# A change to a kernel

A Trainium2 kernel in raw Bass. Each change is traced through the code before it is run; then its result is given, and at the end why.

## The inputs

From the reference program:

~~~python
kernel_name = 'mk_decoder_postln_d1_seqx_r8_5c6ec9'
~~~

The reference program's inputs, by name, type and shape:

~~~text
x: float32 [16, 64, 256]
ctx_1024: float32 [16, 64, 128]
L0_attn_Wq: float32 [256, 256]
L0_attn_Wk: float32 [256, 256]
L0_attn_Wv: float32 [256, 256]
L0_attn_Wo: float32 [256, 256]
L0_attn_Wbeta: float32 [256, 16]
L0_attn_ln_w: float32 [16, 16]
L0_attn_ln_b: float32 [16, 16]
L0_attn_Wg1: float32 [256, 16]
L0_attn_Wg2: float32 [16, 256]
L0_attn_norm_w: float32 [256]
L0_xattn_Wq: float32 [256, 2048]
L0_xattn_Wk: float32 [128, 2048]
L0_xattn_Wv: float32 [128, 2048]
L0_xattn_Wo: float32 [2048, 256]
L0_xattn_gq: float32 [128]
L0_xattn_gk: float32 [128]
L0_ffn_w_gate_up: float32 [1408, 256]
L0_ffn_w_down: float32 [256, 704]
~~~

## The kernel

This version passes the check below. Parts that the changes do not touch are left out, as marked.

~~~python
from contextlib import ExitStack
import concourse.bass as bass
from concourse import mybir
F32 = mybir.dt.float32
BF16 = mybir.dt.bfloat16
ALU = mybir.AluOpType
ACT = mybir.ActivationFunctionType
AX = mybir.AxisListType
P = 128
B, T, D = 16, 64, 256
H, DH, C = 16, 16, 16
NCH = T // C
KT = D // P
XH, XD, CD = 16, 128, 128
FF = 704
NT = B * T // P
CW = KT * B * C
G = KT * B
# ... lines 19 to 24 left out
BANK = 512
GW = 2 * C + 32
NKU = 2 * XH
def decoder_block(nc, x, ctx_in, Wq, Wk, Wv, Wo, Wbeta, ln_w, ln_b, Wg1, Wg2, norm_w,
                  XWq, XWk, XWv, XWo, gq, gk, w1_in, w2_in, out):
    stack = ExitStack()
    with stack:
# ... lines 32 to 49 left out
        mask_h = place("mask_h", 32)
        tri = place("tri", C)
# ... lines 52 to 74 left out
        xt = place("xt", KT * B * T)
# ... lines 76 to 81 left out
        ak = place("ak", G * (C + 32), over="ctx2")
        ttt_at = cursor[0]
        kq = place("kq", NCH * G * 2 * C)
        xn = place("xn", NT * D, over="kq")
        xwk = place("xwk", XH * XD)
        ctxt = place("ctxt", B * T)
        krow = place("krow", BANK, over="ctxt")
        pR = place("pR", NCH * CW)
        onehot = place("onehot", 64)
        kinv = place("kinv", P)
        qbR = place("qbR", NCH * CW)
        sgR = place("sgR", NCH * CW)
# ... lines 94 to 97 left out
        kR = place("kR", NCH * CW)
        tmp1 = place("tmp1", NCH * CW, over="ogt")
        wk, wq, wv = (place(n, KT * D) for n in ("wk", "wq", "wv"))
        wbeta = place("wbeta", KT * H)
        wbg = place("wbg", KT * P)
        wg1 = place("wg1", KT * DH)
        wg2 = place("wg2", D)
        bgt = place("bgt", B * T)
        ss = place("ss", NCH * G)
# ... lines 107 to 111 left out
        khR, sq, gwx, xh = (place(n, w) for n, w in (("khR", CW), ("sq", CW), ("gwx", 2 * CW), ("xh", CW)))
        gw, gx = gwx[:, 0:CW], gwx[:, CW:2 * CW]
        dd = place("dd", CW, over="khR")
        uR = place("uR", CW, over="sq")
        us_ = place("us_", CW, over="gwx")
        ub = place("ub", 2 * CW)
        st = place("st", 2 * CW)
        sup = place("sup", CW)
# ... lines 120 to 122 left out
        qhR, osq, oR = (place(n, CW) for n in ("qhR", "osq", "oR"))
        ovs, osd, ors = (place(n, G) for n in ("ovs", "osd", "ors"))
        cursor[0] = max(cursor[0], prelim_end)
        kb = place("kb", 2 * CW)
        wsc = place("wsc", 16)
        winv = place("winv", 16)
        ksq0, ksq1 = (place(n, BANK) for n in ("ksq0", "ksq1"))
        cursor[0] = at_of["ors"] + G
        ksq2 = place("ksq2", BANK)
        assert cursor[0] <= at_of["kb"]
# ... lines 133 to 151 left out
        qsq = place("qsq", 2 * BANK)
# ... lines 153 to 159 left out
        for n, at in enumerate((at_of["pR"], at_of["qbR"], at_of["sgR"], at_of["pR"] + KT * BANK)):
            cursor[0] = at
            xwq.append(place("xwq%d" % n, KT * BANK))
        cursor[0] = at_of["qbR"] + KT * BANK
        us = place("us", FF)
        assert cursor[0] <= at_of["sgR"]
        cursor[0] = at_of["sgR"] + KT * BANK
# ... lines 167 to 170 left out
        ps = stack.enter_context(nc.psum_tensor("ps", [P, 8 * BANK], F32))
        def bank(n, w=BANK, at=0):
            return ps[:, n * BANK + at:n * BANK + at + w]
# ... lines 174 to 176 left out
        def sem(name):
            if name not in sems:
                sems[name] = stack.enter_context(nc.semaphore(name))
            return sems[name]
        def groups(ap, w):
            return ap.rearrange("p (g w) -> p g w", w=w)
# ... lines 183 to 190 left out
        def mask_of(h):
            return mask_h[:, h * C:h * C + 1]
        kq_g = kq[:, :].rearrange("p (g t s) -> p t g s", t=2, s=C)
        EARLY = (slice(0, 2), slice(2, NT))
        def of_tiles(t, w, part):
            n = CW // KT // NT // w
            return t[:, 0:KT * NT * n * w].rearrange("p (a g w) -> p a g w", a=KT, w=w)[:, :, part.start * n:part.stop * n]
        def sums_of(t, part):
            return t[:, 0:G].rearrange("p (a g) -> p a g", a=KT)[:, :, 2 * part.start:2 * part.stop]
        def unit_of(n):
            return n % 2, n // 4 * 2 + n % 4 // 2
        jobs = []
# ... lines 203 to 220 stand in the diff
            job("s1", n, by="act")
        for n in range(4):
            job("w1t", n, by="act")
        for n in range(8):
            job("mvo", n, by="act")
        job("s2", 0, by="act")
        for n in range(2):
            job("w2t", n, by="act")
        index_of = {(k, key): n for n, (k, key, _) in enumerate(jobs)}
        def emptied_by(n):
            by = jobs[n][2]
            return sem("prep_" + by), sum(1 for j in jobs[:n + 1] if j[2] == by)
# ... lines 233 to 243 left out
        def turn_emptied(kind, i, n=0):
            at = turn_of[(kind, i, n)]
            by = turns[at][3]
            return sem("turn_" + by), sum(1 for t in turns[:at + 1] if t[3] == by)
# ... lines 248 to 251 left out
            tps += [("pt", i - 1, 0), ("pt", i - 1, 1)] * prev
            tps += [("qsum", i, 0)] * (cur and i != 1)
            tps += [("xqt", i - 2, 0)] * last2
            tps += [("qsum", i, 1), ("qss", i, 0)] * cur
            tps += [("x1t", i + 1, 0)] * nxt
        tp_of = {t: n for n, t in enumerate(tps)}
        block = stack.enter_context(nc.Block())
        @block.sync
        def _(sp):
            def load(dst, src, name):
                sp.dma_start(dst, src).then_inc(sem("ld_" + name), 16)
            def load_x():
                flat = x.rearrange("b t d -> (b t) d")
# ... lines 265 to 271 stand in the diff
            for t, v in ((wR, ln_w.rearrange("h e -> (h e)")), (bR, ln_b.rearrange("h e -> (h e)"))):
                for j in range(4):
                    src = v.rearrange("(o a j w) -> o j a w", o=1, j=4, w=32)[:, j]
                    load(t[32 * j:32 * j + 32, :].rearrange("p (a w) -> p a w", w=32), src.broadcast_to([32, KT, 32]), "vec")
            load(w2n[:, :].rearrange("p (k n) -> p k n", n=FF), w2_in.rearrange("(k p) n -> p k n", p=P), "w2")
            for half in range(2):
                load(ctx2[half * T:(half + 1) * T, :].rearrange("p (b c) -> p b c", c=CD), ctx_in.rearrange("b s c -> s b c"), "ctx")
            load(xwv[:, :], XWv, "xwv")
            load(xwo[:, :].rearrange("p (h n) -> p h n", n=D), XWo.rearrange("(h p) n -> p h n", p=XD), "xwo")
            load(xwk[:, :], XWk, "xwk")
            load(gks[:, 0:1], gk.rearrange("(p o) -> p o", o=1), "gain")
            for k in range(KT):
                load(nwc[:, k:k + 1], norm_w.rearrange("(k p o) -> k p o", p=P, o=1)[k], "nw")
            load(gqs[:, 0:1], gq.rearrange("(p o) -> p o", o=1), "gain")
            load(wo[:, :].rearrange("p (k n) -> p k n", k=KT), Wo.rearrange("(k p) n -> p k n", p=P), "wo")
# ... lines 287 to 305 left out
            def load_xwq(qn):
                load(xwq[qn][:, :].rearrange("p (k n) -> p k n", k=KT),
                     XWq[:, qn * BANK:(qn + 1) * BANK].rearrange("(k p) n -> p k n", p=P), "xwq%d" % qn)
            sp.wait_ge(sem("mg_done"), 2 * 2)
            load_xwq(0)
            load_x()
# ... lines 312 to 321 left out
            for half in range(2):
                load(ctx2[half * T:(half + 1) * T, :].rearrange("p (b c) -> p b c", c=CD), ctx_in.rearrange("b s c -> s b c"), "ctx")
# ... lines 324 to 334 left out
            sp.wait_ge(sem("stored1"), 16 * (NT // 2))
        @block.tensor
        def _(pe):
            mm = nc.tensor.matmul
            def wait(pair):
                pe.wait_ge(*pair)
            def open_job(kind, *key):
                n = index_of[(kind, key)]
                if n >= 8:
                    wait(emptied_by(n - 8))
                return n % 8
            def done(ins):
# ... lines 347 to 371 stand in the diff
                for k in range(KT):
# ... lines 373 to 384 stand in the diff
                for t in range(8):
# ... lines 386 to 391 stand in the diff
                for t in range(4):
                    h = n * 4 + t
                    last = nc.tensor.transpose(bank(bk, P, t * P), xwv[:, h * XD:(h + 1) * XD], ident[:, :])
                done(last)
            pe.wait_ge(sem("diag_ready"), 1)
            for n in range(3):
                bk = open_job("s1", n)
                w = min(BANK, NW1 * P - n * BANK)
                last = mm(bank(bk, w), ones[:, :], diag[:, n * BANK:n * BANK + w], start=True, stop=True)
                done(last)
            pe.wait_ge(sem("w1q_ready"), 1)
            for n in range(4):
                k, part = n // 2, n % 2
                bk = open_job("w1t", n)
# ... lines 406 to 409 left out
                done(last)
            pe.wait_ge(sem("ld_xwo"), 16)
            wait(emptied_by(index_of[("xwvt", (3,))]))
            for n in range(8):
                bk = open_job("mvo", n)
                for t in range(2):
                    h = n * 2 + t
                    last = mm(bank(bk, D, t * D), xwvt[:, h * CD:(h + 1) * CD], xwo[:, h * D:(h + 1) * D], start=True, stop=True)
                done(last)
            wait(emptied_by(index_of[("s1", (2,))]))
            pe.wait_ge(sem("diag_ready"), 2)
            bk = open_job("s2", 0)
            done(mm(bank(bk, D), ones[:, :], diag[:, 0:D], start=True, stop=True))
            pe.wait_ge(sem("w2q_ready"), 1)
            for n in range(2):
                bk = open_job("w2t", n)
# ... lines 426 to 432 left out
                done(last)
            def warm(bk, n):
                for _ in range(n):
                    mm(bank(bk), ident_b[:, :], w1t[:, 0:BANK], start=True, stop=True)
            def key_sum(n):
# ... lines 438 to 441 left out
                mm(bank(5)[rows, :], onehot[:, at:at + 32], ksq[n % 4][:, :], start=h < 2, stop=h >= XH - 2).then_inc(sem("k_summed"), 1)
            def key_unit(n):
                if n == 0:
                    pe.wait_ge(sem("ld_xwk"), 16)
                if n < NKU:
# ... lines 447 to 449 left out
                    mm(bank(6 + n % 2), xwk[:, h * XD:(h + 1) * XD], ctxt[:, half * BANK:(half + 1) * BANK], start=True, stop=True)\
# ... lines 451 to 458 left out
            def scores_ttt(c, h):
# ... lines 460 to 463 left out
                for g, j, part in tiles(h):
                    col = ((c * G + g) * 2 + 1) * C
                    last = mm(ps[part, 4 * BANK + g * C:4 * BANK + (g + 1) * C], kb[part, g * 32:(g + 1) * 32],
                              kq[part, col:col + C], start=True, stop=True)
                last.then_inc(sem("a_done"), 1)
            def state_products(c, h):
                pe.wait_ge(sem("s_ready"), 2 * (c - 1) + h + 1)
                for g, j, part in tiles(h):
                    col = (c * G + g) * 2 * C
                    last = mm(ps[part, g * GW:g * GW + 2 * C], st[part, g * 32:(g + 1) * 32],
                              kq[part, col:col + 2 * C], start=g % (BANK // GW) == 0, stop=False, skip_group_check=True)
                last.then_inc(sem("kh_done"), 1)
            def own_terms(c, h):
# ... lines 477 to 479 left out
                w = C + 32 if c < NCH - 1 else C
                for g, j, part in tiles(h):
                    last = mm(ps[part, g * GW + C:g * GW + C + w], ub[part, g * 32:(g + 1) * 32],
                              ak[part, g * (C + 32):g * (C + 32) + w],
                              start=c == 0 and g % (BANK // GW) == 0, stop=True, skip_group_check=True)
                last.then_inc(sem("mg_done"), 1)
            wait(emptied_by(max(n for n in range(len(jobs)) if n % 8 == 4)))
            scores_ttt(0, 0)
            scores_ttt(0, 1)
            for by in ("act", "dve"):
                pe.wait_ge(sem("prep_" + by), sum(1 for j in jobs if j[2] == by))
# ... lines 491 to 525 left out
            def open_turn(kind, i, n=0):
                at = turn_of[(kind, i, n)]
                if at >= 2:
                    wait(turn_emptied(*turns[at - 2][:3]))
# ... lines 530 to 586 left out
            def context_sum(i, n):
# ... lines 588 to 595 left out
                turn_done(mm(bank(bk), ctx2[rows, b * CD:(b + 1) * CD],
                             pt[rows, :].rearrange("p (h q) -> p h q", q=P)[:, :, b2 * T:(b2 + 1) * T], start=True, stop=True))
            def attention_out(i, heads):
                for h in heads:
                    if h == 0:
                        wait(turn_emptied("cp", i, 3))
                        open_turn("y", i)
                    last = mm(bank(6 + turn_of[("y", i, 0)] % 2, D), cxp[:, h * P:(h + 1) * P], mvo[:, h * D:(h + 1) * D],
# ... lines 604 to 613 left out
            def gate_up(i, pieces):
                pe.wait_ge(sem("tp_evac"), tp_of[("xqt", i, 0)] + 1)
                for n in pieces:
                    bk = open_turn("gu", i, n)
                    col = (n % 2) * FF + (n // 2) * FP
                    for k in range(KT):
                        last = mm(bank(bk, FP), xqt[:, k * P:(k + 1) * P], w1t[:, k * 2 * FF + col:k * 2 * FF + col + FP],
# ... lines 621 to 630 left out
            def ffn_down(i):
                pe.wait_ge(sem("tp_evac"), tp_of[("hqt", i, 0)] + 1)
                bk = open_turn("down", i)
                for k in range(NK2):
                    w = P if k < NK2 - 1 else FFL
                    last = mm(bank(bk, D), hqt[0:w, k * P:(k + 1) * P], w2t[0:w, k * D:(k + 1) * D], start=k == 0, stop=k == NK2 - 1)
                turn_done(last)
            def ttt_out(i):
                pe.wait_ge(sem("o_feat"), NCH if i < 2 else NCH + 1)
                bk = open_turn("wo", i)
                for k in range(KT):
                    last = mm(bank(bk, D), ogt[:, k * B * T + i * P:k * B * T + (i + 1) * P], wo[:, k * D:(k + 1) * D],
                              start=k == 0, stop=k == KT - 1)
                turn_done(last)
            def x1_transpose(i):
                pe.wait_ge(sem("x1_ready"), i + 1)
                bk = open_tp("x1t", i, 0)
                for k in range(KT):
                    last = nc.tensor.transpose(bank(bk, P, k * P), xn[:, i * D + k * P:i * D + (k + 1) * P], ident[:, :])
# ... lines 650 to 699 left out
                    square_sums(i, 1)
                if last2:
                    gate_up(i - 2, range(2, 4))
                if cur:
                    scores(i, range(8, XH))
                    sums_by_token(i)
                if prev:
                    attention_out(i - 1, range(0, 8))
                if nxt:
                    x1_transpose(i + 1)
                if prev:
                    attention_out(i - 1, range(8, XH))
# ... lines 712 to 717 stand in the diff
            def emptied(ins):
                ins.then_inc(sem("prep_act"), 1)
            def job_at(kind, *key):
                n = index_of[(kind, key)]
# ... lines 722 to 732 stand in the diff
                    o = kq[:, :].rearrange("p (c a b t s) -> p c a t b s", c=NCH, a=KT, b=B, t=2)
                    for c in range(2):
                        ins = A(o[:, half * 2 + c, hh, 1], bank(bk, CW // 2, c * (CW // 2)).rearrange("p (b s) -> p b s", s=C), ACT.Silu)
                    emptied(ins)
            act.wait_ge(sem("k_sumsq"), 1)
            act.wait_ge(sem("consts"), 2)
            A(sd[:, :], ss[:, :], ACT.Sqrt, bias=eps_t[:, 0:1], scale=1.0).then_inc(sem("k_root"), 1)
            def chunk_halves(t, hh, half):
                return t[:, half * 2 * CW:(half + 1) * 2 * CW].rearrange("p (c a w) -> p c a w", c=2, a=KT)[:, :, hh]
            act.wait_ge(sem("k_sumsq"), 1)
            for half in range(2):
                bk = job_at("beta", half)
                A(bgt[:, half * BANK:(half + 1) * BANK], bank(bk), ACT.Copy).then_inc(sem("bg_copied"), 1)
# ... lines 746 to 759 stand in the diff
            for n in range(3):
                bk = job_at("s1", n)
                w = min(BANK, NW1 * P - n * BANK)
                emptied(A(s1[:, n * BANK:n * BANK + w], bank(bk, w), ACT.Copy))
            for n in range(4):
                bk = job_at("w1t", n)
                k, part = n // 2, n % 2
                lo, hi = (0, 6) if part == 0 else (6, NW1)
                emptied(A(w1t[:, (k * NW1 + lo) * P:(k * NW1 + hi) * P], bank(bk).bitcast(BF16)[:, 0:(hi - lo) * P], ACT.Copy))
            def k_blocks(c):
                if c >= 1:
                    act.wait_ge(sem("a_done"), 2 * c)
                    act.wait_ge(sem("kbr_ready"), c)
                for h in range(2):
                    A(kb[:, :].rearrange("p (g h s) -> p h g s", h=2, s=C)[:, h], kq_g[:, 0, c * G:(c + 1) * G],
                      ACT.Copy, scale=mask_of(h)).then_inc(sem("kb_ready"), 1)
            act.wait_ge(sem("masks"), 2)
            act.wait_ge(sem("k_feat"), 1)
            k_blocks(0)
            for n in range(8):
                bk = job_at("mvo", n)
                emptied(A(mvo[:, n * BANK:(n + 1) * BANK], bank(bk), ACT.Copy))
            bk = job_at("s2", 0)
            emptied(A(s2[:, :], bank(bk, D), ACT.Copy))
            bk = job_at("w2t", 0)
            emptied(A(w2t[:, 0:3 * D], bank(bk).bitcast(BF16)[:, 0:3 * D], ACT.Copy))
            bk = job_at("w2t", 1)
            A(w2t[:, 3 * D:5 * D], bank(bk).bitcast(BF16)[:, 0:2 * D], ACT.Copy)
            emptied(A(w2t[0:FFL, 5 * D:6 * D], bank(bk)[0:FFL, :].bitcast(BF16)[:, 2 * D:3 * D], ACT.Copy))
# ... lines 789 to 791 left out
            for k in range(KT):
                A(wo[:, k * D:(k + 1) * D], wo[:, k * D:(k + 1) * D], ACT.Copy, scale=nwc[:, k:k + 1]).then_inc(sem("wo_scaled"), 1)
            A(gks[:, 1:2], gks[:, 0:1], ACT.Copy, scale=gqs[:, 0:1]).then_inc(sem("gains"), 1)
            act.wait_ge(sem("gains"), 1)
            act.wait_ge(sem("consts"), 2)
            def key_unit(n):
                if n < NKU:
# ... lines 799 to 804 left out
                    A(o, bank(6 + n % 2).rearrange("p (i t) -> p i t", t=P), ACT.Copy, scale=gks[:, 1:2]).then_inc(sem("key_emptied"), 1)
# ... lines 806 to 808 left out
            def root_of(src, dst, ready, n, done):
                act.wait_ge(sem(ready), n)
                A(dst, src, ACT.Sqrt, bias=eps_t[:, 0:1], scale=1.0 / DH).then_inc(sem(done), 1)
# ... lines 812 to 822 left out
            def last_root(n):
                part = EARLY[n // 2]
                act.wait_ge(sem("last_sums"), n + 1)
                A(sums_of(sdc, part), sums_of(vs, part), ACT.Sqrt, bias=eps_t[:, 0:1], scale=1.0 / DH).then_inc(sem("last_sd"), 1)
# ... lines 827 to 860 left out
            def turn(kind, i, n=0):
                at = turn_of[(kind, i, n)]
# ... lines 863 to 866 left out
            def q_copy(i, qn):
# ... lines 868 to 871 left out
                A(qt[:, qn * BANK:(qn + 1) * BANK], bank(n % 2), ACT.Copy).then_inc(sem("q_copied"), 1)
            def q_square(i, qn):
# ... lines 874 to 877 left out
                A(qsq[:, (n % 2) * BANK:(n % 2 + 1) * BANK], bank(n % 2), ACT.Square).then_inc(sem("q_squared"), 1)
# ... lines 879 to 881 left out
            def tp_out(kind, i, n=0):
                at = tp_of[(kind, i, n)]
                src = bank(2 + at % 2)
                act.wait_ge(sem("tp_done"), at + 1)
                if kind == "qsum":
                    ins = A(qsum[:, n * P:(n + 1) * P], src[:, 0:P], ACT.Copy)
                elif kind == "qss":
                    if i >= 1:
                        act.wait_ge(sem("rq_ready"), i)
                        ins = A(qraw_ss[:, :], src[:, 0:XH], ACT.Copy)
                    else:
                        ins = A(qraw_ss[:, :], src[:, 0:XH], ACT.Sqrt, bias=eps_t[:, 1:2], scale=1.0 / XD)
                elif kind == "pt":
                    ins = A(pt[:, n * BANK:(n + 1) * BANK], src, ACT.Copy)
                elif kind == "xqt":
                    ins = A(xqt[:, :], src.bitcast(BF16)[:, 0:KT * P], ACT.Copy)
                elif kind == "hqt":
                    o = src.bitcast(BF16)
                    A(hqt[:, 0:(NK2 - 1) * P], o[:, 0:(NK2 - 1) * P], ACT.Copy)
                    ins = A(hqt[0:FFL, (NK2 - 1) * P:NK2 * P], o[0:FFL, (NK2 - 1) * P:NK2 * P], ACT.Copy)
                else:
                    if i >= 2:
                        act.wait_ge(sem("q_done"), 4 * (i - 2) + 4)
                    ins = A(x1t[:, (i % 2) * D:(i % 2 + 1) * D], src[:, 0:D], ACT.Copy)
                ins.then_inc(sem("tp_evac"), 1)
            def context_out(i, n):
# ... lines 908 to 912 left out
                freed(A(o, bank(bk).rearrange("p (h q) -> p h q", q=T), ACT.Copy))
# ... lines 914 to 969 left out
        def _(dve):
# ... lines 971 to 978 left out
            def step(ins):
                need(mark(ins))
            def emptied(ins):
                ins.then_inc(sem("prep_dve"), 1)
            def job_at(kind, *key):
                n = index_of[(kind, key)]
                dve.wait_ge(sem("job_done"), n + 1)
                return n % 8
            ffn_weights = {"w1": (w1n, NW1, D, w1q, slice(0, NW1)), "w2": (w2n, KT, FF, w2q, slice(NW1, NW1 + KT))}
            def weights_scale(name):
                src, n, w, q, at = ffn_weights[name]
                dve.wait_ge(sem("ld_" + name), 16)
                step(V.tensor_reduce(winv[:, at], groups(src[:, 0:n * w], w), AX.X, ALU.max, apply_absolute_value=True))
                step(V.tensor_scalar(wsc[:, at], winv[:, at], 1.0 / 127.0, Q_EPS, ALU.mult, ALU.max))
                V.reciprocal(winv[:, at], wsc[:, at]).then_inc(sem(name + "_scale"), 1)
            def weights_rounded(name):
# ... lines 995 to 1000 stand in the diff
                o = wbg[:, k * P:(k + 1) * P].rearrange("p (m r a) -> p m r a", r=DH // KT, a=KT)
                V.tensor_copy(o, wbeta[:, k * H:(k + 1) * H].rearrange("p (a m o) -> p m o a", a=KT, o=1)
# ... lines 1003 to 1026 stand in the diff
                for half in range(2):
                    bk = job_at("v", hh, half)
                    emptied(V.transpose(row_major(pR, hh, half), bank(bk).rearrange("p (c w) -> p c w", c=2)))
            dve.wait_ge(sem("k_root"), 1)
            step(V.reciprocal(ss[:, :], sd[:, :]))
            V.tensor_tensor(groups(kR[:, :], DH), groups(kR[:, :], DH), spread(ss[:, :], NCH * G, DH), ALU.mult)\
                .then_inc(sem("k_rows"), 1)
            dve.wait_ge(sem("k_rows"), 1)
            V.transpose(kq_g[:, 0], kR[:, :]).then_inc(sem("k_feat"), 1)
            dve.wait_ge(sem("prep_act"), emptied_by(index_of[("beta", (1,))])[1])
            V.transpose(sgR[:, 0:B * T], tmp1[:, 0:B * T]).then_inc(sem("tmp_free"), 1)
            dve.wait_ge(sem("tmp_free"), 1)
            step(V.tensor_scalar(negeta[:, :].rearrange("p (c a m) -> p c a m", c=NCH, a=KT),
                                 sgR[:, 0:B * T].rearrange("p (c m d) -> p c d m", c=NCH, d=DH)[:, :, 0:KT], -2.0, None, ALU.mult))
            weights_rounded("w1")
            dve.wait_ge(sem("prep_dve"), sum(1 for j in jobs if j[2] == "dve"))
            V.tensor_tensor(pR[:, :], kR[:, :], pR[:, :], ALU.subtract).then_inc(sem("kv_rows"), 1)
            weights_scale("w2")
            dve.wait_ge(sem("prep_act"), emptied_by(index_of[("q", (1, 1))])[1])
            V.transpose(qbR[:, :], kq_g[:, 1]).then_inc(sem("q_rows"), 1)
            dve.wait_ge(sem("prep_act"), emptied_by(index_of[("gate", (1, 1))])[1])
            V.transpose(sgR[:, :], tmp1[:, :]).then_inc(sem("g_rows"), 1)
            weights_rounded("w2")
            ak_g = groups(ak[:, :], C + 32)
            def kb_rows(c):
                dve.wait_ge(sem("kb_ready"), 2 * (c + 1))
                if c == 0:
                    dve.wait_ge(sem("job_done"), index_of[("ctxt", (1,))] + 1)
                if c >= 1:
                    dve.wait_ge(sem("mg_done"), 2 * c)
                V.transpose(ak_g[:, :, C:C + 32], groups(kb[:, :], 32)).then_inc(sem("kbr_ready"), 1)
            def a_masked(c):
                dve.wait_ge(sem("a_done"), 2 * (c + 1))
                m = tri[:, :].rearrange("p (o s) -> p o s", o=1).broadcast_to([P, G, C])
                V.tensor_tensor(ak_g[:, :, 0:C], groups(bank(4), C), m, ALU.mult).then_inc(sem("at_ready"), 1)
            def half_bank(h, lo, hi):
                return ps[:, h * B * GW:(h + 1) * B * GW].rearrange("p (g w) -> p g w", w=GW)[:, :, lo:hi]
            def half_of(t, h, w):
                return groups(t[:, h * B * w:(h + 1) * B * w], w)
            def half(t, h, w=CW // 2):
# ... lines 1067 to 1069 left out
            def gw_of(h):
                return gwx[:, h * CW:h * CW + CW // 2]
            def gx_of(h):
                return gwx[:, h * CW + CW // 2:(h + 1) * CW]
# ... lines 1074 to 1077 left out
            def p_of(c, h):
                return pR[:, c * CW + h * CW // 2:c * CW + (h + 1) * CW // 2]
            def ne_of(c, h):
                return negeta[:, c * G + h * B:c * G + (h + 1) * B]
            def kh_rows(c, h):
                dve.wait_ge(sem("kh_done"), 2 * (c - 1) + h + 1)
                return mark(V.transpose(half_of(khR, h, C), half_bank(h, 0, C)))
            def kh_square(h):
                return mark(V.tensor_tensor(half(sq, h), half(khR, h), half(khR, h), ALU.mult))
            def kh_sums(h):
                V.tensor_reduce(half(vs, h, B), groups(half(sq, h), DH), AX.X, ALU.add).then_inc(sem("vs_ready"), 1)
# ... lines 1089 to 1091 left out
            def x_hat(h):
                return mark(V.tensor_tensor(groups(half(xh, h), DH), groups(half(khR, h), DH), spread(half(rs, h, B), B, DH), ALU.mult))
            def gw_scaled(h):
                return mark(V.tensor_tensor(groups(gw_of(h), 32), groups(half(xh, h), 32), half_feature(w2R, h), ALU.mult))
            def gw_shifted(c, h):
                dve.wait_ge(sem("p_rows"), c + 1)
                return mark(V.tensor_tensor(gw_of(h), gw_of(h), p_of(c, h), ALU.add))
# ... lines 1099 to 1102 left out
            def both_sums(h):
                return mark(V.tensor_reduce(m12[:, h * G:(h + 1) * G], groups(gwx[:, h * CW:(h + 1) * CW], DH), AX.X, ALU.add))
            def centred(c, h, g):
                return mark(V.scalar_tensor_tensor(out=groups(half(dd, h), DH), in0=spread(m1_of(h), B, DH), scalar=-1.0 / DH,
                                                   in1=groups(g, DH), op0=ALU.mult, op1=ALU.add))
            def along_x(h):
                return mark(V.tensor_tensor(groups(gx_of(h), DH), groups(half(xh, h), DH), spread(m2_of(h), B, DH), ALU.mult))
            def across_x(h):
                return mark(V.scalar_tensor_tensor(out=half(dd, h), in0=gx_of(h), scalar=-1.0 / DH, in1=half(dd, h),
                                                   op0=ALU.mult, op1=ALU.add))
            def u_rows(h):
                return mark(V.tensor_tensor(groups(half(uR, h), DH), groups(half(dd, h), DH), spread(half(rn, h, B), B, DH), ALU.mult))
            def u_swap(h):
                V.stream_shuffle(half(us_, h), half(uR, h), [(n + C) % 32 for n in range(32)]).then_inc(sem("u_swapped"), 1)
            def ub_part(h, m, odd):
                o = half(ub, h, CW).rearrange("p (m o h e) -> p o h m e", o=2, h=2, e=DH)[:, odd, m]
                src = half(uR if m == odd else us_, h).rearrange("p (m h e) -> p h m e", h=2, e=DH)[:, m]
# ... lines 1120 to 1128 left out
            def qh_rows(c, h):
                dve.wait_ge(sem("mg_done"), 2 * c + h + 1)
                V.transpose(half_of(qhR, h, C), half_bank(h, C, 2 * C)).then_inc(sem("qh_read"), 1)
            def state_turned(c, h):
                own = slice(h * CW, (h + 1) * CW)
                if c == 0:
                    V.transpose(groups(st[:, own], 32), half_bank(h, 2 * C, GW)).then_inc(sem("s_ready"), 1)
                    return 0
                return mark(V.transpose(groups(sup[:, :], 32), half_bank(h, 2 * C, GW)))
            def state_added(c, h):
                own = slice(h * CW, (h + 1) * CW)
                if c >= 1:
                    V.tensor_tensor(st[:, own], st[:, own], sup[:, :], ALU.add).then_inc(sem("s_ready"), 1)
            def output_sums(n):
                dve.wait_ge(sem("o_squared"), n)
                V.tensor_reduce(ovs[:, :], groups(osq[:, :], DH), AX.X, ALU.add).then_inc(sem("ovs_ready"), 1)
# ... lines 1145 to 1147 left out
            def out_normed():
                return mark(V.tensor_tensor(groups(oR[:, :], DH), groups(qhR[:, :], DH), spread(ors[:, :], G, DH), ALU.mult))
# ... lines 1150 to 1152 left out
            def out_biased(c):
                V.tensor_tensor(oR[:, :], oR[:, :], qbR[:, c * CW:(c + 1) * CW], ALU.add).then_inc(sem("og_ready"), 1)
# ... lines 1155 to 1282 left out
            def last_square(src, n):
                part = EARLY[n // 2]
                x = of_tiles(src, DH, part)
                step(V.tensor_tensor(of_tiles(xh, DH, part), x, x, ALU.mult))
                V.tensor_reduce(sums_of(vs, part), of_tiles(xh, DH, part), AX.X, ALU.add).then_inc(sem("last_sums"), 1)
            def last_scale(src, n):
                part = EARLY[n // 2]
                dve.wait_ge(sem("last_sd"), n + 1)
                step(V.reciprocal(sums_of(rs, part), sums_of(sdc, part)))
                r = sums_of(rs, part)
                r = r.rearrange("p a (g o) -> p a g o", o=1).broadcast_to([P, KT, r.shape[2], DH])
                step(V.tensor_tensor(of_tiles(sup, DH, part), of_tiles(src, DH, part), r, ALU.mult))
            def last_gate(n):
                part, own = EARLY[n // 2], slice((NCH - 1) * CW, NCH * CW)
                o = of_tiles(sup, 32, part)
                dve.wait_ge(sem("out_terms"), 2 * NCH)
                step(V.tensor_tensor(o, o, of_tiles(sgR[:, own], 32, part), ALU.mult))
                step(V.tensor_tensor(o, o, of_tiles(qbR[:, own], 32, part), ALU.add))
# ... lines 1301 to 1316 left out
            def turn(kind, i, n=0):
                at = turn_of[(kind, i, n)]
                dve.wait_ge(sem("turn_done"), at + 1)
                return 6 + at % 2
            def freed(ins, kind, i, n=0):
                ins.then_inc(sem("turn_dve"), 1)
                dve.wait_ge(*turn_emptied(kind, i, n))
            norms = [0]
            def norm_stats(src):
                step(V.bn_stats(st6[:, 0:6], src))
# ... lines 1327 to 1334 left out
            def quantise(dst, src, scale_to):
                step(V.tensor_reduce(am[:, 0:1], src, AX.X, ALU.max, apply_absolute_value=True))
                step(V.tensor_scalar(scale_to, am[:, 0:1], 1.0 / 127.0, Q_EPS, ALU.mult, ALU.max))
                step(V.reciprocal(inv[:, 0:1], scale_to))
                step(V.tensor_scalar(dst[0], src, inv[:, 0:1], ROUND, ALU.mult, ALU.add))
                return V.tensor_scalar(dst[1], dst[0], ROUND, None, ALU.subtract)
            def sh_of(t):
                return sh[:, 8 * (t % 2):8 * (t % 2) + 1]
            def x3_out(t):
                step(V.scalar_tensor_tensor(out=rr[:, :], in0=yd[:, :], scalar=sh_of(t), in1=x2[:, (t % 3) * D:(t % 3 + 1) * D],
                                            op0=ALU.mult, op1=ALU.add))
                norm_stats(rr[:, :])
                if t >= 2:
# ... lines 1348 to 1354 stand in the diff
                    last_gate(2)
                    last_square(sup, 3)
                    key_scales()
                    last_scale(sup, 3)
                    last_out(2)
                if nxt2:
                    bk = turn("wo", i + 2)
                    freed(V.tensor_tensor(rw[:, :], bank(bk, D), xn[:, (i + 2) * D:(i + 3) * D], ALU.add), "wo", i + 2)
                if last3:
                    bk = turn("down", i - 3)
                    freed(V.tensor_tensor(yd[:, :], bank(bk, D), s2[:, :], ALU.mult), "down", i - 3)
                if last3 and i != NT + 1:
                    x3_out(i - 3)
                if nxt2:
# ... lines 1369 to 1371 left out
                    norm_apply(xn[:, (i + 2) * D:(i + 3) * D], rw[:, :]).then_inc(sem("x1_ready"), 1)
# ... lines 1373 to 1381 left out
                if cur:
                    z = pr[:, (i % 2) * XH * T:(i % 2 + 1) * XH * T]
                    s = ps[:, 4 * BANK:6 * BANK]
# ... lines 1385 to 1390 left out
                    step(V.tensor_reduce(mx[:, :], groups(z, T), AX.X, ALU.max))
                    V.tensor_tensor(groups(z, T), groups(z, T), spread(mx[:, :], XH, T), ALU.subtract).then_inc(sem("s_shifted"), 1)
                    if i == 0:
# ... lines 1394 to 1397 left out
                        V.tensor_tensor(groups(z, T), groups(z, T), spread(rq[:, :], XH, T), ALU.mult).then_inc(sem("z_ready"), 1)
                if last2:
                    dve.wait_ge(*turn_emptied("gu", t, 3))
                    dve.wait_ge(sem("sg_ready"), 2 * t + 2)
                    step(V.scalar_tensor_tensor(out=us[:, :], in0=us[:, :], scalar=sc, in1=sg[:, :], op0=ALU.mult, op1=ALU.mult))
# ... lines 1403 to 1405 left out
                if cur:
                    dve.wait_ge(sem("e_ready"), i + 1)
                    step(V.tensor_reduce(sm[:, :], groups(z, T), AX.X, ALU.add))
                    V.reciprocal(rsm[:, :], sm[:, :]).then_inc(sem("rsm_ready"), 1)
                    if i == 0:
                        dve.wait_ge(sem("rsm_ready"), 1)
                        V.tensor_tensor(groups(z, T), groups(z, T), spread(rsm[:, :], XH, T), ALU.mult).then_inc(sem("p_ready"), 1)
                if prev:
# ... lines 1414 to 1416 left out
                    freed(V.tensor_tensor(rr[:, :], bank(bk, D), xn[:, t * D:(t + 1) * D], ALU.add), "y", t)
                    norm_stats(rr[:, :])
                    step(norm_apply(xo, rr[:, :]))
# ... lines 1420 to 1423 left out
        def _(pool):
            GP = nc.gpsimd
            steps = [0]
            def step(ins):
                steps[0] += 1
                ins.then_inc(sem("pool_step"), 1)
                pool.wait_ge(sem("pool_step"), steps[0])
            GP.memset(wg2[:, :], 0.0).then_inc(sem("wg2_zero"), 1)
# ... lines 1432 to 1436 left out
            step(GP.memset(eps_t[:, 0:1], TTT_EPS))
# ... lines 1438 to 1440 left out
            step(GP.memset(kb[:, 0:2 * P], 1.0))
            o = kb[:, 0:P].rearrange("p (j h s) -> p j h s", j=4, h=2)
            step(GP.affine_select(out=o, in_=o, compare_op=ALU.is_ge, fill=0.0, base=0,
                                  pattern=[[-32, 4], [-16, 2], [0, C]], channel_multiplier=1))
            step(GP.affine_select(out=o, in_=o, compare_op=ALU.is_ge, fill=0.0, base=C - 1,
                                  pattern=[[32, 4], [16, 2], [0, C]], channel_multiplier=-1))
            o = kb[:, P:2 * P].rearrange("p (m c) -> p m c", c=C)
            step(GP.affine_select(out=o, in_=o, compare_op=ALU.is_ge, fill=0.0, base=0,
                                  pattern=[[-16, 8], [0, C]], channel_multiplier=1))
            step(GP.affine_select(out=o, in_=o, compare_op=ALU.is_ge, fill=0.0, base=0,
                                  pattern=[[16, 8], [1, C]], channel_multiplier=-1))
            step(GP.memset(onehot[:, :], 0.0))
            GP.memset(onehot[:, 31:32], 1.0).then_inc(sem("mask_parts"), 1)
            pool.wait_ge(sem("ld_vec"), 16 * 8)
            step(GP.tensor_tensor(w2R[:, :], wR[:, :], wR[:, :], ALU.mult))
            idb = ident[:, :].rearrange("p (o w) -> p o w", o=1)
            pool.wait_ge(sem("w1_scale"), 1)
            GP.tensor_tensor(groups(w1n[:, :], D), groups(w1n[:, :], D), spread(winv[:, 0:NW1], NW1, D), ALU.mult)\
                .then_inc(sem("w1_scaled"), 1)
            GP.tensor_tensor(groups(diag[:, :], P), idb.broadcast_to([P, NW1, P]), spread(wsc[:, 0:NW1], NW1, P), ALU.mult)\
                .then_inc(sem("diag_ready"), 1)
            pool.wait_ge(sem("kv_rows"), 1)
            def p_rows(c):
                own = slice(c * CW, (c + 1) * CW)
                step(GP.tensor_tensor(chunk4(pR[:, own]), chunk4(pR[:, own]), per_feature(bR[:, :]), ALU.add))
# ... lines 1466 to 1468 left out
            GP.tensor_tensor(groups(w2n[:, :], FF), groups(w2n[:, :], FF), spread(winv[:, NW1:NW1 + KT], KT, FF), ALU.mult)\
                .then_inc(sem("w2_scaled"), 1)
            pool.wait_ge(sem("job_done"), index_of[("s1", (2,))] + 1)
            GP.tensor_tensor(groups(diag[:, 0:D], P), idb.broadcast_to([P, KT, P]), spread(wsc[:, NW1:NW1 + KT], KT, P), ALU.mult)\
# ... lines 1473 to 1476 left out
            for c in range(NCH):
                own = slice(c * CW, (c + 1) * CW)
                GP.tensor_tensor(chunk4(qbR[:, own]), chunk4(qbR[:, own]), per_feature(bR[:, :]), ALU.add).then_inc(sem("q_bias"), 1)
# ... lines 1480 to 1494 left out
            for i, cur, prev, last2, last3, nxt, nxt2 in pipeline():
# ... lines 1496 to 1506 left out
                if cur and i > 0:
                    pool.wait_ge(sem("rq_ready"), i + 1)
                    pool.wait_ge(sem("s_shifted"), i + 1)
                    GP.tensor_tensor(groups(z, T), groups(z, T), spread(rq[:, :], XH, T), ALU.mult).then_inc(sem("z_ready"), 1)
                    pool.wait_ge(sem("rsm_ready"), i + 1)
                    GP.tensor_tensor(groups(z, T), groups(z, T), spread(rsm[:, :], XH, T), ALU.mult).then_inc(sem("p_ready"), 1)
# ... lines 1513 to 1536 left out
~~~

## The check

Each version is built for the chip and then run in the instruction-level simulator with its race detector on. The run must end, and the outputs must be finite and agree with the reference within bounds. A version can fail by a data race, a semaphore race, a deadlock, NaN or inf, wrong values, a read of memory that it has not written, or a refusal by the build. The simulator fills memory that was never written with NaN and refuses most reads of bytes that still belong to an earlier tile.

## Change 1, to the kernel above

~~~diff
--- before.py
+++ after.py
@@ -203,18 +203,21 @@
         def job(kind, *key, by):
             jobs.append((kind, key, by))
         for n in range(4):
-            job("xt", n, by="act" if n < 2 else "dve")
-        for kind, by in (("k", "dve"), ("q", "act"), ("v", "dve")):
+            job("xt", n, by="act" if n % 2 == 0 else "dve")
+        for half in range(2):
+            for hh in range(KT):
+                job("k", hh, half, by="dve")
+        for kind, by in (("q", "act"), ("v", "dve")):
             for hh in range(KT):
                 for half in range(2):
                     job(kind, hh, half, by=by)
         for half in range(2):
             job("beta", half, by="act")
+        for n in range(2):
+            job("ctxt", n, by="act")
         for hh in range(KT):
             for half in range(2):
                 job("gate", hh, half, by="act")
-        for n in range(2):
-            job("ctxt", n, by="act")
         for n in range(4):
             job("xwvt", n, by="act")
         for n in range(3):
@@ -265,7 +268,9 @@
                 for half in range(2):
                     load(xn[:, half * 4 * D:(half + 1) * 4 * D].rearrange("p (i d) -> p i d", d=D),
                          flat[half * 512:(half + 1) * 512, :].rearrange("(i p) d -> p i d", p=P), "x")
-            load_x()
+            for bb in range(4):
+                load(xn[32 * bb:32 * bb + 32, 0:4 * D].rearrange("p (i d) -> p i d", d=D),
+                     x.rearrange("(i b) t d -> b t i d", b=4)[bb, 0:T // 2], "x0")
             for t, w, name in ((wk, Wk, "wk"), (wq, Wq, "wq"), (wv, Wv, "wv"), (wbeta, Wbeta, "wb"), (wg1, Wg1, "wg")):
                 load(t[:, :].rearrange("p (k n) -> p k n", k=KT), w.rearrange("(k p) n -> p k n", p=P), name)
             load(w1n[:, :].rearrange("p (k n) -> p k n", n=D), w1_in.rearrange("(k p) n -> p k n", p=P), "w1")
@@ -347,25 +352,31 @@
                 ins.then_inc(sem("job_done"), 1)
             pe.wait_ge(sem("consts"), 2)
             for n in range(4):
-                kt_, half = n // 2, n % 2
+                half, kt_ = n // 2, n % 2
                 if kt_ == 0:
-                    pe.wait_ge(sem("ld_x"), 32)
+                    pe.wait_ge(sem("ld_x%d" % half), 64)
                 bk = open_job("xt", n)
                 for t in range(4):
                     i = half * 4 + t
                     last = nc.tensor.transpose(bank(bk, P, t * P), xn[:, i * D + kt_ * P:i * D + (kt_ + 1) * P], ident[:, :])
                 done(last)
-            for n in range(4):
-                wait(emptied_by(n))
-            for kind, w in (("k", wk), ("q", wq), ("v", wv)):
+            def projected(kind, w, hh, half):
+                bk = open_job(kind, hh, half)
+                for k in range(KT):
+                    last = mm(bank(bk), w[:, k * D + hh * P:k * D + (hh + 1) * P],
+                              xt[:, k * B * T + half * BANK:k * B * T + (half + 1) * BANK], start=k == 0, stop=k == KT - 1)
+                done(last)
+            pe.wait_ge(sem("ld_wk"), 16)
+            for half in range(2):
+                wait(emptied_by(2 * half))
+                wait(emptied_by(2 * half + 1))
+                for hh in range(KT):
+                    projected("k", wk, hh, half)
+            for kind, w in (("q", wq), ("v", wv)):
                 pe.wait_ge(sem("ld_w" + kind), 16)
                 for hh in range(KT):
                     for half in range(2):
-                        bk = open_job(kind, hh, half)
-                        for k in range(KT):
-                            last = mm(bank(bk), w[:, k * D + hh * P:k * D + (hh + 1) * P],
-                                      xt[:, k * B * T + half * BANK:k * B * T + (half + 1) * BANK], start=k == 0, stop=k == KT - 1)
-                        done(last)
+                        projected(kind, w, hh, half)
             pe.wait_ge(sem("wbg_ready"), 2 * KT)
             for half in range(2):
                 bk = open_job("beta", half)
@@ -373,12 +384,6 @@
                     last = mm(bank(bk), wbg[:, k * P:(k + 1) * P],
                               xt[:, k * B * T + half * BANK:k * B * T + (half + 1) * BANK], start=k == 0, stop=k == KT - 1)
                 done(last)
-            pe.wait_ge(sem("ld_wg2"), 16 * (H // KT))
-            pe.wait_ge(sem("bg_copied"), 2)
-            for hh in range(KT):
-                for half in range(2):
-                    bk = open_job("gate", hh, half)
-                    done(mm(bank(bk), wg2[:, hh * P:(hh + 1) * P], bgt[:, half * BANK:(half + 1) * BANK], start=True, stop=True))
             pe.wait_ge(sem("ld_ctx"), 32)
             for n in range(2):
                 bk = open_job("ctxt", n)
@@ -386,6 +391,12 @@
                     b = n * 8 + t
                     last = nc.tensor.transpose(bank(bk, T, t * T), ctx2[0:T, b * CD:(b + 1) * CD], ident[0:T, 0:T])
                 done(last)
+            pe.wait_ge(sem("ld_wg2"), 16 * (H // KT))
+            pe.wait_ge(sem("bg_copied"), 2)
+            for hh in range(KT):
+                for half in range(2):
+                    bk = open_job("gate", hh, half)
+                    done(mm(bank(bk), wg2[:, hh * P:(hh + 1) * P], bgt[:, half * BANK:(half + 1) * BANK], start=True, stop=True))
             pe.wait_ge(sem("ld_xwv"), 16)
             for n in range(4):
                 bk = open_job("xwvt", n)
@@ -712,6 +723,9 @@
         @block.scalar
         def _(act):
             A = nc.scalar.activation
+            for bb in range(4):
+                act.dma_start(xn[32 * bb:32 * bb + 32, 4 * D:8 * D].rearrange("p (i d) -> p i d", d=D),
+                              x.rearrange("(i b) t d -> b t i d", b=4)[bb, T // 2:T]).then_inc(sem("ld_x1"), 16)
             act.wait_ge(sem("wg2_zero"), 1)
             for m in range(H // KT):
                 act.dma_start(wg2[m * DH + KT:m * DH + 2 * KT, :], Wg2[m * KT:(m + 1) * KT, :]).then_inc(sem("ld_wg2"), 16)
@@ -722,11 +736,11 @@
                 act.wait_ge(sem("job_done"), n + 1)
                 return n % 8
             def xt_view(n):
-                k, half = n // 2, n % 2
-                return xt[:, k * B * T:(k + 1) * B * T].rearrange("p (c b s) -> p b c s", c=NCH, b=B)[:, half * 8:half * 8 + 8]
-            for n in range(2):
+                half, k = n // 2, n % 2
+                return xt[:, k * B * T:(k + 1) * B * T].rearrange("p (c b s) -> p b c s", c=NCH, b=B)[:, :, half * 2:half * 2 + 2]
+            for n in range(0, 4, 2):
                 bk = job_at("xt", n)
-                emptied(A(xt_view(n), bank(bk).rearrange("p (b c s) -> p b c s", b=8, c=NCH), ACT.Copy))
+                emptied(A(xt_view(n), bank(bk).rearrange("p (b c s) -> p b c s", b=B, c=2), ACT.Copy))
             for hh in range(KT):
                 for half in range(2):
                     bk = job_at("q", hh, half)
@@ -746,14 +760,14 @@
             for half in range(2):
                 bk = job_at("beta", half)
                 emptied(A(tmp1[:, half * BANK:(half + 1) * BANK], bank(bk), ACT.Sigmoid))
+            for n in range(2):
+                bk = job_at("ctxt", n)
+                emptied(A(ctxt[:, n * BANK:(n + 1) * BANK], bank(bk), ACT.Copy))
             act.wait_ge(sem("tmp_free"), 1)
             for hh in range(KT):
                 for half in range(2):
                     bk = job_at("gate", hh, half)
                     emptied(A(chunk_halves(tmp1, hh, half), bank(bk).rearrange("p (c w) -> p c w", c=2), ACT.Sigmoid))
-            for n in range(2):
-                bk = job_at("ctxt", n)
-                emptied(A(ctxt[:, n * BANK:(n + 1) * BANK], bank(bk), ACT.Copy))
             for n in range(4):
                 bk = job_at("xwvt", n)
                 emptied(A(xwvt[:, n * BANK:(n + 1) * BANK], bank(bk), ACT.Copy))
@@ -995,6 +1009,24 @@
                 src, n, w, q, at = ffn_weights[name]
                 dve.wait_ge(sem(name + "_scaled"), 1)
                 V.tensor_scalar(q[:, 0:n * w], src[:, 0:n * w], ROUND, ROUND, ALU.add, ALU.subtract).then_inc(sem(name + "q_ready"), 1)
+            for n in range(1, 4, 2):
+                bk = job_at("xt", n)
+                half, k = n // 2, n % 2
+                o = xt[:, k * B * T:(k + 1) * B * T].rearrange("p (c b s) -> p b c s", c=NCH, b=B)[:, :, half * 2:half * 2 + 2]
+                emptied(V.tensor_copy(o, bank(bk).rearrange("p (b c s) -> p b c s", b=B, c=2)))
+            def row_major(t, hh, half):
+                return t[:, half * 2 * CW:(half + 1) * 2 * CW].rearrange("p (c a w) -> p c a w", c=2, a=KT)[:, :, hh]
+            dve.wait_ge(sem("mask_parts"), 1)
+            V.tensor_reduce(mask_h[:, :], kb[:, 0:P].rearrange("p (j w) -> p w j", w=32), AX.X, ALU.add).then_inc(sem("masks"), 1)
+            V.tensor_reduce(tri[:, :], kb[:, P:2 * P].rearrange("p (j w) -> p w j", w=C), AX.X, ALU.add).then_inc(sem("masks"), 1)
+            for half in range(2):
+                for hh in range(KT):
+                    bk = job_at("k", hh, half)
+                    emptied(V.transpose(row_major(kR, hh, half), bank(bk).rearrange("p (c w) -> p c w", c=2)))
+            nk = sum(1 for j in jobs[:index_of[("k", (1, 1))] + 1] if j[2] == "dve")
+            dve.wait_ge(sem("prep_dve"), nk)
+            step(V.tensor_tensor(tmp1[:, :], kR[:, :], kR[:, :], ALU.mult))
+            V.tensor_reduce(ss[:, :], groups(tmp1[:, :], DH), AX.X, ALU.add).then_inc(sem("k_sumsq"), 1)
             dve.wait_ge(sem("ld_wb"), 16)
             dve.wait_ge(sem("ld_wg"), 16)
             for k in range(KT):
@@ -1003,24 +1035,6 @@
                               .broadcast_to([P, H // KT, DH // KT, KT])).then_inc(sem("wbg_ready"), 1)
                 dve.wait_ge(sem("wbg_ready"), 2 * k + 1)
                 V.tensor_copy(o[:, :, 1], wg1[:, k * DH:(k + 1) * DH].rearrange("p (m a) -> p m a", a=KT)).then_inc(sem("wbg_ready"), 1)
-            for n in range(2, 4):
-                bk = job_at("xt", n)
-                k, half = n // 2, n % 2
-                o = xt[:, k * B * T:(k + 1) * B * T].rearrange("p (c b s) -> p b c s", c=NCH, b=B)[:, half * 8:half * 8 + 8]
-                emptied(V.tensor_copy(o, bank(bk).rearrange("p (b c s) -> p b c s", b=8, c=NCH)))
-            def row_major(t, hh, half):
-                return t[:, half * 2 * CW:(half + 1) * 2 * CW].rearrange("p (c a w) -> p c a w", c=2, a=KT)[:, :, hh]
-            dve.wait_ge(sem("mask_parts"), 1)
-            V.tensor_reduce(mask_h[:, :], kb[:, 0:P].rearrange("p (j w) -> p w j", w=32), AX.X, ALU.add).then_inc(sem("masks"), 1)
-            V.tensor_reduce(tri[:, :], kb[:, P:2 * P].rearrange("p (j w) -> p w j", w=C), AX.X, ALU.add).then_inc(sem("masks"), 1)
-            for hh in range(KT):
-                for half in range(2):
-                    bk = job_at("k", hh, half)
-                    emptied(V.transpose(row_major(kR, hh, half), bank(bk).rearrange("p (c w) -> p c w", c=2)))
-            nk = sum(1 for j in jobs[:index_of[("k", (1, 1))] + 1] if j[2] == "dve")
-            dve.wait_ge(sem("prep_dve"), nk)
-            step(V.tensor_tensor(tmp1[:, :], kR[:, :], kR[:, :], ALU.mult))
-            V.tensor_reduce(ss[:, :], groups(tmp1[:, :], DH), AX.X, ALU.add).then_inc(sem("k_sumsq"), 1)
             dve.wait_ge(sem("k_sumsq"), 1)
             weights_scale("w1")
             for hh in range(KT):
@@ -1348,7 +1362,7 @@
                     dve.wait_ge(sem("stored%d" % (t % 2)), 16 * (t // 2))
                 norm_apply(x3[:, (t % 2) * D:(t % 2 + 1) * D], rr[:, :]).then_inc(sem("x3_ready"), 1)
                 dve.wait_ge(sem("x3_ready"), t + 1)
-            dve.wait_ge(sem("ld_x"), 64)
+            dve.wait_ge(sem("ld_x"), 32)
             for i, cur, prev, last2, last3, nxt, nxt2 in pipeline():
                 if i == 0:
                     last_scale(qhR, 2)
~~~

### Trace

1. Hunks in order.
- Job list: xt jobs are assigned by parity, k jobs run half outer and hh inner, ctxt moves ahead of gate. This shifts indices, PSUM banks `n % 8` and the `prep_act`/`prep_dve` counts.
- sync: the first `load_x()` becomes four DMAs into `xn` columns 0:4D, semaphore `ld_x0`.
- tensor: xt waits on `ld_x%d`; the k/q/v loop becomes `projected`, with waits per half for k.
- tensor: the gate block moves below ctxt (two hunks).
- scalar: four DMAs into `xn` columns 4D:8D, semaphore `ld_x1`.
- scalar: `xt_view` and the xt loop; ctxt copies move before `tmp_free`.
- vector: xt, masks, k and `k_sumsq` move before the `wbg` copies.
- vector: `ld_x` wait goes from 64 to 32.

2. Job indices. xt is 0..3 (act 0 and 2, dve 1 and 3). k is (0,0),(1,0),(0,1),(1,1) at 4..7. q is 8..11, v 12..15, beta 16..17, ctxt 18..19, gate 20..23, xwvt 24..27, s1 28..30, w1t 31..34, mvo 35..42, s2 43, w2t 44..45. Does PE issue in that order? `job_at` waits on `job_done` at n + 1, so a mismatch would free a reader too early. PE runs xt 0..3, k by half then hh, q and v by hh then half, beta, ctxt, gate, xwvt, and so on. The order is the same throughout.

3. Does each emptying engine increment in list order? `emptied_by` counts jobs of the same engine. Act: xt 0, xt 2, four q, two beta, two ctxt, four gate, xwvt: `range(0, 4, 2)` and the moved ctxt loop agree with the list. The counts are xt 1, 2; q 3..6; beta 7, 8; ctxt 9, 10; gate 11..14. Vector: xt 1, xt 3, then k with half outer, then v: counts 1, 2, 3..6, 7..10. `nk` takes `jobs[:8]`, which gives 6, exactly the point where all four k transposes have landed. Closed.

4. x addressing. The source `"(i b) t d -> b t i d", b=4` at `[bb, 0:T // 2]` has shape [32, 4, 256], with batch i*4+bb and t in 0..31. The destination is partitions 32*bb..32*bb+31, viewed [32, 4, 256]. So xn[32*bb+t, i*D+d] holds x[i*4+bb, t, d]. The act DMAs put t 32..63 into columns 4D:8D, tiles 4..7. The partition comes from dim 0 only, and the four bb cover all 128 partitions.

5. Does the transposed column order match the new view? In half 0, tile i lands at bank column i*128 + bb*32 + t, which is (i*4+bb)*32 + c*16 + s with c in 0..1. The view `(b c s)` with b=16, c=2 reads exactly that. The destination slice `[:, :, half*2:half*2+2]` of `(c b s)` is [128, 16, 2, 16]. For half 1, t - 32 gives c 2..3. The last job, n=3, is half 1, k 1, on both sides (`half, kt_ = n // 2, n % 2`). The operands keep a partition dim and three free dims; source and destination counts are both 512. Addresses agree.

6. Is a k product able to read an xt half not yet written? `projected("k", wk, hh, 0)` reads `xt[:, k*1024 + 0 : k*1024 + 512]` for both k. In c-major order those columns are c 0 and 1, written by jobs 0 (k=0, act) and 1 (k=1, dve). The waits `emptied_by(0)` and `emptied_by(1)` are prep_act 1 and prep_dve 1. Half 1 waits prep_act 2 and prep_dve 2. q, v and beta issue after all four waits on the same engine. Closed by `wait(emptied_by(2 * half))` and `wait(emptied_by(2 * half + 1))`.

7. Load waits. `ld_x0` gets 4*16 = 64 from SP, `ld_x1` 64 from ACT; PE waits for 64 at n=0 and n=2, the full totals. Several DMAs share each semaphore, which the Trainium skill (DMA: Bandwidth & Descriptors) warns about for partial counts; a full total means every engine of every DMA has posted, so it is sound here.

8. `xn` lies over `kq`: 2048 of 4096 columns. Can a kq write overtake a transpose read or an x DMA? Act's Silu writes kq after `job_done` of job 8 or later. PE matmuls complete in program order, so the transposes 0..3 are done by then, and those followed `ld_x0` and `ld_x1`. The DVE write `V.transpose(kq_g[:, 0], kR)` follows `k_root`, hence the k jobs. The later `load_x()` follows `mg_done` at 4, which PE reaches long after. It adds 32 to `ld_x`, the only printed increments left, so a wait of 32 is the full total. Other uses of `ld_x` in omitted lines cannot be checked; every printed one agrees.

9. PSUM reuse. q 8..11 take banks 0..3 after `emptied_by(0..3)`. v 12..15 take 4..7 after k is emptied by dve. beta 16, 17 wait for q 8, 9; ctxt 18, 19 wait for q 10, 11; gate 20..23 wait for v 12..15; xwvt 24..27 wait for beta and ctxt; s1 28..30 and w1t 31 wait for gate 20..23. Every reuse by a job passes `open_job`. No two engines share a bank unordered.

10. Deadlock by the moved vector work? DVE needs xt 1 and 3, `mask_parts` (pool reaches it without any printed wait on DVE), then k. PE gives k using xt and `wk` only. Act needs q (PE, after xt) and then `k_sumsq` (DVE, after k). DVE then copies `wbg`, needing only `ld_wb` and `ld_wg`. PE's v needs k emptied, already done; beta needs `wbg_ready` 4, which no longer waits for anything behind beta. DVE's v transposes need PE's v, issued before beta. Act gives `k_root` before waiting for beta. No cycle.

11. Gate and ctxt. Act copies ctxt before waiting on `tmp_free`. PE's ctxt needs `ld_ctx` 32 and q emptied, neither behind `tmp_free`. `tmp_free` needs DVE past v and `k_root`, and prep_act 8, which is beta (1), already given. Gate needs `bg_copied` 2 and v emptied. The wait for gate (1,1) is prep_act 14, computed from the list. Closed without a cycle.

12. tmp1 and ctxt bytes. DVE squares kR into tmp1, then reduces it with the `k_sumsq` increment; act's Sigmoid into tmp1 comes after `k_sumsq`. The transposed sgR read of tmp1 precedes `tmp_free`, which gate waits for. The ctxt copy is earlier in time now; the printed alias of its bytes is `krow`, whose uses are left out. `ak` over `ctx2` is still held by `job_done` at `index_of[("ctxt", (1,))] + 1`.

13. Same-engine neighbours on DVE. The square reads kR after the `nk` wait, `step` guards tmp1 before the reduce, and the second `wbg` copy waits on `wbg_ready` 2k+1. The following `k_sumsq` wait is kept before `weights_scale("w1")`. The last consumer, the reciprocal of `sd`, still waits on `k_root`.

14. Forecast. No fault follows from the printed lines. The riskiest new access is the early k product on half of xt; it is closed by the paired `emptied_by(2 * half)` and `emptied_by(2 * half + 1)` waits together with the c-major slice of `xt_view`. The remaining doubt is an omitted wait on `ld_x`. The version is expected to pass.

Verdict before the run: it passes the check (chance of passing: 90 in 100).

### Result

The version passed the check.

## Why change 1 passed

A near version failed with a data race:

~~~text
RaceCondition: Single-core race (core 0)
READ(xt_72) without proper synchronization with prior op WRITE(xt_72) which is Activation instruction #10, but this READ is only synchronized with Activation instructions through #9.
Prior Instruction I-3581 : ACT Activation wait:S[job_done]>=3 out=[dt.float32@xt_72_set+128:[[2048, 128], [16, 8], [256, 4], [1, 16]]] in=[dt.float32@ps_set+1024:[[4096, 128], [1, 512]], 0, 1, 0] func=ActivationFunctionType.Copy  update:S[prep_act]++1
[cut]
~~~

From that version to this one (the hunks that bear on the fault; 2 others are left out):

~~~diff
--- before.py
+++ after.py
@@ -268,6 +268,8 @@
                 for half in range(2):
                     load(xn[:, half * 4 * D:(half + 1) * 4 * D].rearrange("p (i d) -> p i d", d=D),
-                         flat[half * 512:(half + 1) * 512, :].rearrange("(i p) d -> p i d", p=P), "x%d" % half)
-            load_x()
+                         flat[half * 512:(half + 1) * 512, :].rearrange("(i p) d -> p i d", p=P), "x")
+            for bb in range(4):
+                load(xn[32 * bb:32 * bb + 32, 0:4 * D].rearrange("p (i d) -> p i d", d=D),
+                     x.rearrange("(i b) t d -> b t i d", b=4)[bb, 0:T // 2], "x0")
             for t, w, name in ((wk, Wk, "wk"), (wq, Wq, "wq"), (wv, Wv, "wv"), (wbeta, Wbeta, "wb"), (wg1, Wg1, "wg")):
                 load(t[:, :].rearrange("p (k n) -> p k n", k=KT), w.rearrange("(k p) n -> p k n", p=P), name)
@@ -722,4 +724,7 @@
         def _(act):
             A = nc.scalar.activation
+            for bb in range(4):
+                act.dma_start(xn[32 * bb:32 * bb + 32, 4 * D:8 * D].rearrange("p (i d) -> p i d", d=D),
+                              x.rearrange("(i b) t d -> b t i d", b=4)[bb, T // 2:T]).then_inc(sem("ld_x1"), 16)
             act.wait_ge(sem("wg2_zero"), 1)
             for m in range(H // KT):
@@ -733,8 +738,8 @@
             def xt_view(n):
                 half, k = n // 2, n % 2
-                return xt[:, k * B * T:(k + 1) * B * T].rearrange("p (c b s) -> p b c s", c=NCH, b=B)[:, half * 8:half * 8 + 8]
+                return xt[:, k * B * T:(k + 1) * B * T].rearrange("p (c b s) -> p b c s", c=NCH, b=B)[:, :, half * 2:half * 2 + 2]
             for n in range(0, 4, 2):
                 bk = job_at("xt", n)
-                emptied(A(xt_view(n), bank(bk).rearrange("p (b c s) -> p b c s", b=8, c=NCH), ACT.Copy))
+                emptied(A(xt_view(n), bank(bk).rearrange("p (b c s) -> p b c s", b=B, c=2), ACT.Copy))
             for hh in range(KT):
                 for half in range(2):
@@ -1008,6 +1013,6 @@
                 bk = job_at("xt", n)
                 half, k = n // 2, n % 2
-                o = xt[:, k * B * T:(k + 1) * B * T].rearrange("p (c b s) -> p b c s", c=NCH, b=B)[:, half * 8:half * 8 + 8]
-                emptied(V.tensor_copy(o, bank(bk).rearrange("p (b c s) -> p b c s", b=8, c=NCH)))
+                o = xt[:, k * B * T:(k + 1) * B * T].rearrange("p (c b s) -> p b c s", c=NCH, b=B)[:, :, half * 2:half * 2 + 2]
+                emptied(V.tensor_copy(o, bank(bk).rearrange("p (b c s) -> p b c s", b=B, c=2)))
             def row_major(t, hh, half):
                 return t[:, half * 2 * CW:(half + 1) * 2 * CW].rearrange("p (c a w) -> p c a w", c=2, a=KT)[:, :, hh]
~~~

The risk is the early k product. `projected("k", wk, hh, 0)` reads `xt` columns 0:512 for each k after only `wait(emptied_by(0))` and `wait(emptied_by(1))`. `xt` is ordered c, b, s, so those columns are chunks 0 and 1 of all 16 batches. The passing view, `[:, :, half * 2:half * 2 + 2]`, makes jobs 0 and 1 write exactly those chunks. The x loads split each batch's tokens at `T // 2`, so that the transposed bank holds 16 batches by two chunks.

The near version sliced `half * 8:half * 8 + 8`: batches 8 to 15 for all four chunks came from jobs 2 and 3. Its message shows this. The prior write waits for `job_done` at 3, so it is job 2. It starts at element 128, which is batch 8 times 16, and has 8 batches and 4 chunks. Half 0 of the product covers elements 128 to 255 of chunk 0, yet its wait reaches only Activation #9, not #10. The reading instruction is cut; it is likely this k matmul. The vector half in the near version had the same slice, so job 3 would likely race too (not run).

The rule comes from the message: a read must be ordered after every prior write of its bytes. The code's column order decides which writes those are.

The trace in hindsight. The forecast was right. Steps 5 and 6 decided it: the view writes chunks 0 and 1 in jobs 0 and 1, which are the columns half 0 of k reads. The recounts agree: k at jobs 4..7, vector count 6 at `nk`, `prep_act` 8 at the last beta, 2048 of 4096 columns for `xn`.

"No longer" in step 10 is wrong: before the change the printed `wbg` copies waited only on `ld_wb`, `ld_wg` and `wbg_ready`, so they waited for nothing behind beta then either. Step 8 (other `ld_x` uses), step 10 (the pool's path to `mask_parts`) and step 12 (`krow`) rested partly on left-out lines. The simulator's pass settles those for the check, and settles nothing about the chip.

To carry over. When a wait on all producers is split into one wait per half, check that each producer's half covers the same bytes as the consumer's half in the buffer's stored order; here a split by batch did not match a read by chunk.
